# A change to a kernel

A Trainium2 kernel in Tile for eight cores. Each change is traced through the code before it is run; then its result is given, and at the end why.

## The inputs

From the reference program:

~~~python
kernel_name = 'mk_xattn_ffn_d1_seqx_r4_842b16'
~~~

The reference program's inputs, by name, type and shape, before any split over the cores:

~~~text
x: bfloat16 [8, 512, 256]
ctx_1024: bfloat16 [8, 512, 256]
L0_xattn_wq: bfloat16 [256, 256]
L0_xattn_bq: bfloat16 [256]
L0_xattn_wk: bfloat16 [256, 256]
L0_xattn_bk: bfloat16 [256]
L0_xattn_wv: bfloat16 [256, 256]
L0_xattn_bv: bfloat16 [256]
L0_xattn_wo: bfloat16 [256, 256]
L0_xattn_bo: bfloat16 [256]
L0_ffn_Wg: bfloat16 [256, 8]
L0_ffn_bg: bfloat16 [8]
L0_ffn_W1: bfloat16 [8, 256, 512]
L0_ffn_b1: bfloat16 [8, 512]
L0_ffn_W2: bfloat16 [8, 512, 256]
L0_ffn_b2: bfloat16 [8, 256]
~~~

## The kernel

This version passes the check below. Lines that stand in the diff are not repeated here, as marked.

~~~python
import ml_dtypes
import numpy as np
import concourse.bass as bass
import concourse.tile as tile
from concourse import mybir
BF = mybir.dt.bfloat16
F32 = mybir.dt.float32
# ... lines 8 to 122 stand in the diff
                for o in range(2):
                    nc.tensor.transpose(pt[:, kb, o * 128 : (o + 1) * 128], w_sb[k][:, o, kb * 128 : (kb + 1) * 128], ident)
            if k in "qk":
                o_ap, i_ap = dst[:, :, :, 0:16], pt[:].rearrange("p k (h d) -> p k h d", d=16)
            else:
                o_ap, i_ap = dst[:], pt[:]
            if eng is nc.scalar:
# ... lines 130 to 163 stand in the diff
                for kb in range(2):
                    nc.tensor.matmul(p_[:, ti, :], lhsT=ctxT[:, kb, t * 128 : (t + 1) * 128], rhs=wvT[:, kb, :], start=kb == 0, stop=kb == 1)
            nc.vector.tensor_tensor(
                out=vaug[:, 2 * t2 : 2 * t2 + 2, :, 0:16],
                in0=p_[:].rearrange("p t (h d) -> p t h d", d=16),
# ... lines 169 to 193 stand in the diff
            for qb in range(4):
                for g in range(4):
                    for j in range(4):
                        p_ = psM((128, T))
                        nc.tensor.matmul(
                            p_[:], lhsT=qT[32 * j : 32 * j + 32, g, qb * 128 : (qb + 1) * 128],
                            rhs=kT[32 * j : 32 * j + 32, g, :], start=True, stop=True,
                        )
                        nc.vector.tensor_reduce(out=mneg[:, qb, j, g : g + 1], in_=p_[:], axis=AX.X, op=ALU.max)
            nc.vector.tensor_scalar(out=mnb[:], in0=mneg[:], scalar1=-1.0, scalar2=None, op0=ALU.mult)
            for j in range(4):
                p_ = psM((4, T), BF)
                for qb in range(4):
                    nc.tensor.transpose(p_[:, qb * 128 : (qb + 1) * 128], mnb[:, qb, j, :], ident)
                mT = wk.tile([4, T], BF, name="mT")
# ... lines 209 to 346 stand in the diff
~~~

## The check

Each version is built for the chip and then run in the instruction-level simulator with its race detector on. The run must end, and the outputs must be finite and agree with the reference within bounds. A version can fail by a data race, a semaphore race, a deadlock, NaN or inf, wrong values, a read of memory that it has not written, or a refusal by the build. The simulator fills memory that was never written with NaN and refuses most reads of bytes that still belong to an earlier tile. Tile gives a tile its slot at its first write; tiles of one tag take their slots in the order in which the code first writes them, while other ready work may be reordered; a deadlock over slots is found when the kernel is built.

## Change 1, to the kernel above

~~~diff
--- before.py
+++ after.py
@@ -8,115 +8,114 @@
 ACT = mybir.ActivationFunctionType
 ALU = mybir.AluOpType
 AX = mybir.AxisListType
+ET = mybir.EngineType
 NH, DH, D, T, E, HID = 16, 16, 256, 512, 8, 512
-NCH = 2
-QC = T // NCH
-NQB = QC // 128
+NC = 4
 SAFE = 64.0
 def input_shard_spec():
     ax = ("core_a", "core_b", "hbm")
     return {"x": (ax, None, None), "ctx_1024": (ax, None, None)}
 def _consts():
-    c = np.zeros((128, 128 + 64), np.float32)
+    c = np.zeros((128, 128 + 128 + 128), np.float32)
     c[:, :128] = np.eye(128)
-    for g in range(4):
-        for j in range(4):
-            c[32 * j : 32 * j + 16, 128 + g * 16 + 4 * g + j] = 1.0
+    for j in range(4):
+        c[32 * j + 16, 128 + 32 * j : 128 + 32 * j + 32] = 1.0
+        for g in range(4):
+            c[32 * j : 32 * j + 16, 256 + 32 * g + j] = 1.0
     return c.astype(ml_dtypes.bfloat16)
 def kernel(tc: tile.TileContext, ins: dict, outs: list) -> None:
     nc = tc.nc
     out = outs[0]
     consts_d = nc.inline_tensor(_consts(), name="kconsts")
     nc.scalar.preload_act_table_set("natural_log_exp_and_others")
+    gd = [nc.dram_tensor(f"gdram{c}", [E, 128], BF) for c in range(NC)]
     with (
         tc.sbuf_pool(name="res", bufs=1) as res,
         tc.sbuf_pool(name="pt", bufs=6) as ptp,
         tc.sbuf_pool(name="wk", bufs=2) as wk,
         tc.psum_pool(name="ps", bufs=2) as ps,
+        tc.manual_schedule(engines={ET.PE, ET.Activation}),
     ):
         def psS(dt=F32, shape=(128, 2, 512)):
-            return ps.tile(list(shape), dt, tag="s", name="s")
+            return ps.tile(list(shape), dt, tag="s", name="s", bufs=3)
         def psM(shape, dt=F32):
-            return ps.tile(list(shape), dt, tag="m", name="m")
+            return ps.tile(list(shape), dt, tag="m", name="m", bufs=2)
         x_sb = res.tile([128, 4, D], BF, name="x_sb")
         ctx_sb = res.tile([128, 4, D], BF, name="ctx_sb")
         w_sb = {k: res.tile([128, 2, D], BF, name="w_" + k) for k in "qkvo"}
-        cst = res.tile([128, 192], BF, name="cst")
+        cst = res.tile([128, 384], BF, name="cst")
         b1r = res.tile([32, 128], BF, name="b1r")
         bqr = res.tile([4, 128], BF, name="bqr")
         bkr = res.tile([4, 128], BF, name="bkr")
         bv_bc = res.tile([128, D], BF, name="bv_bc")
-        bo_bc = res.tile([128, D], BF, name="bo_bc")
         bg_bc = res.tile([128, E], BF, name="bg_bc")
         wg_sb = res.tile([128, 2, E], BF, name="wg_sb")
-        b2_sb = res.tile([E, D], BF, name="b2_sb")
+        b2_sb = res.tile([128, D], BF, name="b2_sb")
         w1_sb = res.tile([128, 2 * E, HID], BF, name="w1_sb")
         w2_sb = res.tile([128, 4 * E, D], BF, name="w2_sb")
-        ident = cst[:, 0:128]
-        nc.sync.dma_start(out=ctx_sb[:], in_=ins["ctx_1024"][0].rearrange("(t p) d -> p t d", p=128))
-        nc.scalar.dma_start(out=x_sb[:], in_=ins["x"][0].rearrange("(t p) d -> p t d", p=128))
-        nc.gpsimd.dma_start(out=cst[:], in_=consts_d[:, :])
+        wqT = res.tile([128, 2, NH, 32], BF, name="wqT")
+        wkT = res.tile([128, 2, NH, 32], BF, name="wkT")
+        wvT = res.tile([128, 2, D], BF, name="wvT")
+        wop = res.tile([128, 2, NH, 32], BF, name="wop")
+        woT = res.tile([128, 4, D], BF, name="woT")
+        vaug = res.tile([128, 4, NH, 32], BF, name="vaug")
+        qT = res.tile([128, 4, T], BF, name="qT")
+        kT = res.tile([128, 4, T], BF, name="kT")
+        ident, sel, blk = cst[:, 0:128], cst[:, 128:256], cst[:, 256:384]
+        xv = ins["x"][0].rearrange("(t p) d -> p t d", p=128)
         def wload(eng, k):
             eng.dma_start(out=w_sb[k][:], in_=ins["L0_xattn_w" + k].rearrange("(o p) i -> p o i", p=128))
-        wload(nc.sync, "k")
-        wload(nc.scalar, "q")
-        wload(nc.sync, "v")
         nc.gpsimd.memset(bqr[:], 0.0)
         nc.gpsimd.memset(bkr[:], 0.0)
         nc.gpsimd.memset(bkr[:].rearrange("g (j d) -> g j d", d=32)[:, :, 16:17], 1.0)
+        nc.scalar.dma_start(out=x_sb[:, 0:1, :], in_=xv[:, 0:1, :])
+        nc.sync.dma_start(out=cst[:], in_=consts_d[:, :])
+        nc.sync.dma_start(out=ctx_sb[:], in_=ins["ctx_1024"][0].rearrange("(t p) d -> p t d", p=128))
+        wload(nc.scalar, "k")
+        wload(nc.sync, "q")
         nc.gpsimd.dma_start(out=bqr[:].rearrange("g (j d) -> g j d", d=32)[:, :, 0:16], in_=ins["L0_xattn_bq"].rearrange("(g j d) -> g j d", g=4, j=4))
         nc.gpsimd.dma_start(out=bkr[:].rearrange("g (j d) -> g j d", d=32)[:, :, 0:16], in_=ins["L0_xattn_bk"].rearrange("(g j d) -> g j d", g=4, j=4))
+        wload(nc.scalar, "v")
+        nc.sync.dma_start(out=x_sb[:, 1:4, :], in_=xv[:, 1:4, :])
+        nc.gpsimd.dma_start(out=bv_bc[:], in_=ins["L0_xattn_bv"][:].partition_broadcast(128))
         nc.sync.dma_start(out=b1r[:], in_=ins["L0_ffn_b1"].rearrange("e (h p) -> (e h) p", p=128))
-        nc.gpsimd.dma_start(out=bv_bc[:], in_=ins["L0_xattn_bv"][:].partition_broadcast(128))
         wload(nc.sync, "o")
-        nc.gpsimd.dma_start(out=bo_bc[:], in_=ins["L0_xattn_bo"][:].partition_broadcast(128))
         nc.gpsimd.dma_start(out=bg_bc[:], in_=ins["L0_ffn_bg"][:].partition_broadcast(128))
         nc.sync.dma_start(out=wg_sb[:], in_=ins["L0_ffn_Wg"].rearrange("(k p) e -> p k e", p=128))
-        nc.sync.dma_start(out=b2_sb[:], in_=ins["L0_ffn_b2"][:, :])
         w1v = ins["L0_ffn_W1"].rearrange("e (k p) h -> p (e k) h", p=128)
         w2v = ins["L0_ffn_W2"].rearrange("e (h p) d -> p (e h) d", p=128)
         for i in range(2):
             nc.sync.dma_start(out=w1_sb[:, 8 * i : 8 * i + 8, :], in_=w1v[:, 8 * i : 8 * i + 8, :])
+        for i in range(2):
             nc.sync.dma_start(out=w2_sb[:, 16 * i : 16 * i + 16, :], in_=w2v[:, 16 * i : 16 * i + 16, :])
-        wqT = res.tile([128, 2, NH, 32], BF, name="wqT")
-        wkT = res.tile([128, 2, NH, 32], BF, name="wkT")
-        wvT = res.tile([128, 2, D], BF, name="wvT")
-        woT = res.tile([128, 2, D], BF, name="woT")
-        vaug = res.tile([128, 4, NH, 17], BF, name="vaug")
-        nc.gpsimd.memset(wkT[:], 0.0)
+        cpw = res.tile([128, 8], F32, name="cpw")
+        cex = res.tile([128, 8], F32, name="cex")
+        iot = res.tile([128, E], F32, name="iot")
+        onec = res.tile([128, 1], BF, name="onec")
+        gTs = res.tile([128, NC, 128], BF, name="gTs")
+        gpad = res.tile([128, NC, 128], BF, name="gpad")
+        nc.vector.memset(wkT[:], 0.0)
+        nc.vector.memset(cpw[:], -0.5)
         nc.gpsimd.memset(wqT[:], 0.0)
-        nc.gpsimd.memset(vaug[:, :, :, 16:17], 1.0)
-        def layernorm(src, nb, tagp):
-            st = wk.tile([128, nb, 6], F32, name="st" + tagp)
-            mv = wk.tile([128, nb, 2], F32, name="mv" + tagp)
-            rs = wk.tile([128, nb], F32, name="rs" + tagp)
-            xn = wk.tile([128, nb, D], BF, name="xn" + tagp)
-            for b in range(nb):
-                nc.vector.bn_stats(out=st[:, b, :], in_=src[:, b, :])
-            for b in range(nb):
-                nc.vector.bn_aggr(out=mv[:, b, :], in_=st[:, b, :])
-            ve = wk.tile([128, nb], F32, name="ve" + tagp)
-            nc.vector.tensor_scalar(out=ve[:], in0=mv[:, :, 1], scalar1=1e-5, scalar2=None, op0=ALU.add)
-            nc.scalar.activation(out=rs[:], in_=ve[:], func=ACT.Ln)
-            nc.scalar.activation(out=rs[:], in_=rs[:], func=ACT.Exp, scale=-0.5)
-            for b in range(nb):
-                nc.vector.tensor_scalar(
-                    out=xn[:, b, :], in0=src[:, b, :], scalar1=mv[:, b, 0:1], scalar2=rs[:, b : b + 1],
-                    op0=ALU.subtract, op1=ALU.mult,
-                )
-            return xn
-        def transpose_tok(src, nb, eng, name, pool):
-            dst = pool.tile([128, 2, nb * 128], BF, name=name)
-            pt = psM((128, 2, nb * 128), BF)
-            for k in range(2):
-                for b in range(nb):
-                    nc.tensor.transpose(pt[:, k, b * 128 : (b + 1) * 128], src[:, b, k * 128 : (k + 1) * 128], ident)
-            if eng is nc.scalar:
-                nc.scalar.copy(out=dst[:], in_=pt[:])
-            else:
-                nc.vector.tensor_copy(out=dst[:], in_=pt[:])
-            return dst
-        ctxT = transpose_tok(ctx_sb, 4, nc.scalar, "ctxT", res)
+        nc.gpsimd.memset(vaug[:, :, :, 16:32], 1.0)
+        nc.gpsimd.memset(wop[:], 0.0)
+        nc.gpsimd.memset(cex[:], float(np.e))
+        nc.gpsimd.memset(b2_sb[:], 0.0)
+        nc.gpsimd.memset(gpad[:], 0.0)
+        nc.gpsimd.memset(onec[:], 1.0)
+        for e in range(E):
+            nc.gpsimd.memset(iot[:, e : e + 1], float(e))
+        nc.sync.dma_start(out=b2_sb[0:E, :], in_=ins["L0_ffn_b2"][:, :])
+        def ln_rows(src, dst, tg):
+            st = wk.tile([128, 6], F32, name="st" + tg)
+            mv = wk.tile([128, 2], F32, name="mv" + tg)
+            ve = wk.tile([128, 1], F32, name="ve" + tg)
+            rs = wk.tile([128, 1], F32, name="rs" + tg)
+            nc.vector.bn_stats(out=st[:], in_=src)
+            nc.vector.bn_aggr(out=mv[:], in_=st[:])
+            nc.vector.tensor_scalar(out=ve[:], in0=mv[:, 1:2], scalar1=1e-5, scalar2=None, op0=ALU.add)
+            nc.gpsimd.tensor_tensor(out=rs[:], in0=ve[:], in1=cpw[:, 0:1], op=ALU.pow)
+            nc.vector.tensor_scalar(out=dst, in0=src, scalar1=mv[:, 0:1], scalar2=rs[:, 0:1], op0=ALU.subtract, op1=ALU.mult)
         def wtrans(k, dst, eng):
             pt = psM((128, 2, D), BF)
             for kb in range(2):
@@ -130,34 +129,35 @@
                 nc.scalar.copy(out=o_ap, in_=i_ap)
             else:
                 nc.vector.tensor_copy(out=o_ap, in_=i_ap)
-        wtrans("k", wkT, nc.scalar)
-        xn = layernorm(x_sb, 4, "1")
-        wtrans("q", wqT, nc.scalar)
-        wtrans("v", wvT, nc.scalar)
-        bpt = psM((128, 40), BF)
-        nc.tensor.transpose(bpt[:, 0:32], b1r[:], ident[0:32, 0:32])
-        nc.tensor.transpose(bpt[:, 32:36], bqr[:], ident[0:4, 0:4])
-        nc.tensor.transpose(bpt[:, 36:40], bkr[:], ident[0:4, 0:4])
+        xn = res.tile([128, 4, D], BF, name="xn")
+        xnT = res.tile([128, 2, T], BF, name="xnT")
+        ctxT = res.tile([128, 2, T], BF, name="ctxT")
         bT = res.tile([128, 40], F32, name="bT")
-        nc.vector.tensor_copy(out=bT[:], in_=bpt[:])
-        xnT = transpose_tok(xn, 4, nc.vector, "xnT", res)
-        qT = res.tile([128, 4, T], BF, name="qT")
-        kT = res.tile([128, 4, T], BF, name="kT")
-        def qkproj(wT, src, dst, boff):
-            wv_ = wT[:].rearrange("p k h d -> p k (h d)")
-            for g2 in range(2):
-                p_ = psS()
-                for gi in range(2):
-                    g = 2 * g2 + gi
-                    for kb in range(2):
-                        nc.tensor.matmul(p_[:, gi, :], lhsT=wv_[:, kb, g * 128 : (g + 1) * 128], rhs=src[:, kb, :], start=kb == 0, stop=kb == 1)
-                    if gi == 0:
-                        nc.vector.tensor_scalar(out=dst[:, g, :], in0=p_[:, gi, :], scalar1=bT[:, boff + g : boff + g + 1], scalar2=None, op0=ALU.add)
-                    else:
-                        nc.scalar.activation(out=dst[:, g, :], in_=p_[:, gi, :], func=ACT.Identity, bias=bT[:, boff + g : boff + g + 1])
-        qkproj(wkT, ctxT, kT, 36)
-        qkproj(wqT, xnT, qT, 32)
-        for t2 in range(2):
+        wqv = wqT[:].rearrange("p k h d -> p k (h d)")
+        wkv = wkT[:].rearrange("p k h d -> p k (h d)")
+        def q_trans(c):
+            pt = psM((128, 2, 128), BF)
+            for k in range(2):
+                nc.tensor.transpose(pt[:, k, :], xn[:, c, k * 128 : (k + 1) * 128], ident)
+            nc.vector.tensor_copy(out=xnT[:, :, c * 128 : (c + 1) * 128], in_=pt[:])
+        def q_proj(c):
+            p_ = psM((128, 4, 128))
+            for g in range(4):
+                for kb in range(2):
+                    nc.tensor.matmul(p_[:, g, :], lhsT=wqv[:, kb, g * 128 : (g + 1) * 128], rhs=xnT[:, kb, c * 128 : (c + 1) * 128], start=kb == 0, stop=kb == 1)
+            nc.vector.tensor_tensor(
+                out=qT[:, :, c * 128 : (c + 1) * 128], in0=p_[:],
+                in1=bT[:, 32:36].rearrange("p (g o) -> p g o", o=1).to_broadcast([128, 4, 128]), op=ALU.add,
+            )
+        def k_proj(g, eng):
+            p_ = psM((128, T))
+            for kb in range(2):
+                nc.tensor.matmul(p_[:], lhsT=wkv[:, kb, g * 128 : (g + 1) * 128], rhs=ctxT[:, kb, :], start=kb == 0, stop=kb == 1)
+            if eng is nc.vector:
+                nc.vector.tensor_scalar(out=kT[:, g, :], in0=p_[:], scalar1=bT[:, 36 + g : 37 + g], scalar2=None, op0=ALU.add)
+            else:
+                nc.scalar.activation(out=kT[:, g, :], in_=p_[:], func=ACT.Identity, bias=bT[:, 36 + g : 37 + g])
+        def v_proj(t2):
             p_ = psM((128, 2, D))
             for ti in range(2):
                 t = 2 * t2 + ti
@@ -169,25 +169,203 @@
                 in1=bv_bc[:].rearrange("p (o h d) -> p o h d", o=1, d=16).to_broadcast([128, 2, NH, DH]),
                 op=ALU.add,
             )
-        wtrans("o", woT, nc.vector)
+        def bias_trans():
+            bpt = psM((128, 40), BF)
+            nc.tensor.transpose(bpt[:, 32:36], bqr[:], ident[0:4, 0:4])
+            nc.tensor.transpose(bpt[:, 36:40], bkr[:], ident[0:4, 0:4])
+            nc.tensor.transpose(bpt[:, 0:32], b1r[:], ident[0:32, 0:32])
+            nc.vector.tensor_copy(out=bT[:], in_=bpt[:])
+        def wo_prep():
+            for o in range(2):
+                pt = psM((128, 4, 128), BF)
+                for g in range(4):
+                    nc.tensor.transpose(pt[:, g, :], wop[:, o, 4 * g : 4 * g + 4, :].rearrange("p h d -> p (h d)"), ident)
+                nc.vector.tensor_copy(out=woT[:, :, o * 128 : (o + 1) * 128], in_=pt[:])
+            nc.sync.dma_start(out=woT[16:17, 0, :], in_=ins["L0_xattn_bo"].rearrange("(o d) -> o d", o=1))
+        def S(i):
+            c, g = divmod(i, 4)
+            ss = [psS(), psS()]
+            for kb in range(4):
+                for j in range(4):
+                    nc.tensor.matmul(
+                        ss[j // 2][:, j % 2, kb * 128 : (kb + 1) * 128],
+                        lhsT=kT[32 * j : 32 * j + 32, g, kb * 128 : (kb + 1) * 128],
+                        rhs=qT[32 * j : 32 * j + 32, g, c * 128 : (c + 1) * 128],
+                        start=True, stop=True,
+                    )
+            return ss
+        def EXP(s_):
+            pt = ptp.tile([128, 2, 4, 128], BF, name="pt")
+            nc.scalar.activation(out=pt[:].rearrange("p a b q -> p a (b q)"), in_=s_[:], func=ACT.Exp, scale=0.25)
+            return pt
+        U = [res.tile([128, 4, 128], BF, name=f"U{c}") for c in range(NC)]
+        def PV(i, pts):
+            c, g = divmod(i, 4)
+            pv = psM((128, 128))
+            for kb in range(4):
+                for j in range(4):
+                    nc.tensor.matmul(
+                        pv[32 * j : 32 * j + 32, :], lhsT=vaug[:, kb, 4 * g + j, :], rhs=pts[j // 2][:, j % 2, kb, :],
+                        start=kb == 0, stop=kb == 3,
+                    )
+            nc.vector.tensor_copy(out=U[c][:, g, :], in_=pv[:])
+        x1 = [res.tile([128, D], F32, name=f"x1_{c}") for c in range(NC)]
+        xn2T = [res.tile([128, 2, 128], BF, name=f"xn2T{c}") for c in range(NC)]
+        ha = [res.tile([128, E, 4, 128], BF, name=f"ha{c}") for c in range(NC)]
+        G = [res.tile([128, E, 128], BF, name=f"G{c}") for c in range(NC)]
+        attnT = [res.tile([128, 4, 128], BF, name=f"attnT{c}") for c in range(NC)]
+        xn2 = [res.tile([128, D], BF, name=f"xn2_{c}") for c in range(NC)]
+        def ch_sel(c):
+            z = psM((128, 512))
+            nc.tensor.matmul(z[:], lhsT=sel, rhs=U[c][:].rearrange("p g q -> p (g q)"), start=True, stop=True)
+            nc.vector.tensor_tensor(out=attnT[c][:].rearrange("p g q -> p (g q)"), in0=U[c][:].rearrange("p g q -> p (g q)"), in1=z[:], op=ALU.divide)
+        def ch_out(c):
+            p_ = psM((128, D))
+            for g in range(4):
+                nc.tensor.matmul(p_[:], lhsT=attnT[c][:, g, :], rhs=woT[:, g, :], start=g == 0, stop=g == 3)
+            nc.vector.tensor_tensor(out=x1[c][:], in0=p_[:], in1=x_sb[:, c, :], op=ALU.add)
+            ln_rows(x1[c][:], xn2[c][:], "2")
+        def ch_tr(c):
+            pt = psM((128, 2, 128), BF)
+            for k in range(2):
+                nc.tensor.transpose(pt[:, k, :], xn2[c][:, k * 128 : (k + 1) * 128], ident)
+            nc.vector.tensor_copy(out=xn2T[c][:], in_=pt[:])
+        def ch_lg(c):
+            lg = psM((128, E))
+            for kb in range(2):
+                nc.tensor.matmul(lg[:], lhsT=xn2T[c][:, kb, :], rhs=wg_sb[:, kb, :], start=kb == 0, stop=kb == 1)
+            z = wk.tile([128, E], F32, name="z")
+            nc.vector.tensor_tensor(out=z[:], in0=lg[:], in1=bg_bc[:], op=ALU.add)
+            m8 = wk.tile([128, 8], F32, name="m8")
+            ix = wk.tile([128, 8], mybir.dt.uint32, name="ix")
+            nc.vector.max(out=m8[:], in_=z[:])
+            nc.vector.max_index(out=ix[:], in_max=m8[:], in_values=z[:])
+            P = nc.gpsimd
+            zs = wk.tile([128, E], F32, name="zs")
+            P.tensor_scalar(out=zs[:], in0=z[:], scalar1=m8[:, 0:1], scalar2=0.2, op0=ALU.subtract, op1=ALU.mult)
+            pr = wk.tile([128, E], F32, name="pr")
+            P.tensor_tensor(out=pr[:], in0=cex[:], in1=zs[:], op=ALU.pow)
+            ixf = wk.tile([128, 2], F32, name="ixf")
+            P.tensor_copy(out=ixf[:], in_=ix[:, 0:2])
+            mk = wk.tile([128, E], F32, name="mk")
+            mk2 = wk.tile([128, E], F32, name="mk2")
+            P.tensor_scalar(out=mk[:], in0=iot[:], scalar1=ixf[:, 0:1], scalar2=None, op0=ALU.is_equal)
+            P.tensor_scalar(out=mk2[:], in0=iot[:], scalar1=ixf[:, 1:2], scalar2=None, op0=ALU.is_equal)
+            P.tensor_tensor(out=mk[:], in0=mk[:], in1=mk2[:], op=ALU.add)
+            ssum = wk.tile([128, 1], F32, name="ssum")
+            nc.vector.tensor_reduce(out=ssum[:], in_=pr[:], axis=AX.X, op=ALU.add)
+            pm = wk.tile([128, E], F32, name="pm")
+            P.tensor_tensor(out=pm[:], in0=pr[:], in1=mk[:], op=ALU.mult)
+            den = wk.tile([128, 1], F32, name="den")
+            nc.vector.tensor_reduce(out=den[:], in_=pm[:], axis=AX.X, op=ALU.add)
+            nc.vector.scalar_tensor_tensor(out=den[:], in0=ssum[:], scalar=1e-9, in1=den[:], op0=ALU.mult, op1=ALU.add)
+            P.tensor_tensor(out=gpad[:, c, 0:E], in0=pm[:], in1=den[:, 0:1].to_broadcast([128, E]), op=ALU.divide)
+        def ch_gt(c):
+            gp = psM((128, 128), BF)
+            nc.tensor.transpose(gp[:], gpad[:, c, :], ident)
+            nc.vector.tensor_copy(out=gTs[:, c, :], in_=gp[:])
+            nc.sync.dma_start(out=gd[c][:, :], in_=gTs[0:E, c, :])
+            nc.sync.dma_start(out=G[c][:], in_=gd[c][:, :].partition_broadcast(128))
+        def w1_unit(c, e, pool):
+            hp = pool((128, 4, 128)) if pool is psM else psS()[:, 0, :].rearrange("p (h q) -> p h q", h=4)
+            for hb in range(4):
+                for kb in range(2):
+                    nc.tensor.matmul(hp[:, hb, :], lhsT=w1_sb[:, 2 * e + kb, hb * 128 : (hb + 1) * 128], rhs=xn2T[c][:, kb, :], start=kb == 0, stop=kb == 1)
+            nc.vector.tensor_tensor(
+                out=ha[c][:, e], in0=hp[:] if pool is psM else hp,
+                in1=bT[:, 4 * e : 4 * e + 4].rearrange("p (h o) -> p h o", o=1).to_broadcast([128, 4, 128]), op=ALU.add,
+            )
         sq = res.tile([128, 2, 4, T], BF, name="sq")
-        nc.gpsimd.tensor_tensor(out=sq[:, 0], in0=qT[:], in1=qT[:], op=ALU.mult)
-        nc.vector.tensor_tensor(out=sq[:, 1], in0=kT[:], in1=kT[:], op=ALU.mult)
-        n2 = psS()
-        for i in range(2):
+        def guard_sq():
+            nc.gpsimd.tensor_tensor(out=sq[:, 1], in0=kT[:], in1=kT[:], op=ALU.mult)
+            nc.gpsimd.tensor_tensor(out=sq[:, 0], in0=qT[:], in1=qT[:], op=ALU.mult)
+        mxt = res.tile([128, 2], F32, name="mxt")
+        def guard_n2(i):
+            n2 = psM((128, T))
             for g in range(4):
-                nc.tensor.matmul(n2[0:16, i, :], lhsT=cst[:, 128 + 16 * g : 144 + 16 * g], rhs=sq[:, i, g, :], start=g == 0, stop=g == 3)
-        mx = res.tile([16, 2], F32, name="mx")
-        nc.vector.tensor_reduce(out=mx[:], in_=n2[0:16], axis=AX.X, op=ALU.max)
-        fl = res.tile([16, 1], BF, name="fl")
-        nc.vector.tensor_scalar(out=fl[:], in0=mx[:, 0:1], scalar1=mx[:, 1:2], scalar2=float((4 * SAFE) ** 2), op0=ALU.mult, op1=ALU.is_gt)
-        ones = res.tile([16, 1], BF, name="ones")
-        nc.vector.memset(ones[:], 1.0)
-        fp = psM((1, 1))
-        nc.tensor.matmul(fp[:], lhsT=fl[:], rhs=ones[:], start=True, stop=True)
+                nc.tensor.matmul(n2[32 * g : 32 * g + 32, :], lhsT=blk[:, 32 * g : 32 * g + 32], rhs=sq[:, i, g, :], start=True, stop=True)
+            nc.vector.tensor_reduce(out=mxt[:, i : i + 1], in_=n2[:], axis=AX.X, op=ALU.max)
         fi = res.tile([1, 1], mybir.dt.int32, name="fi")
-        nc.vector.tensor_copy(out=fi[:], in_=fp[:])
-        flag = nc.values_load(fi[0:1, 0:1], min_val=0, max_val=16)
+        def guard_flag():
+            fl = res.tile([128, 1], BF, name="fl")
+            nc.vector.tensor_scalar(out=fl[:], in0=mxt[:, 0:1], scalar1=mxt[:, 1:2], scalar2=float((4 * SAFE) ** 2), op0=ALU.mult, op1=ALU.is_gt)
+            fp = psM((1, 1))
+            nc.tensor.matmul(fp[:], lhsT=fl[:], rhs=onec[:], start=True, stop=True)
+            nc.vector.tensor_copy(out=fi[:], in_=fp[:])
+        wtrans("k", wkT, nc.scalar)
+        for t2 in range(2):
+            pt = psS(BF, (128, 2, 256))
+            for k in range(2):
+                for b in range(2):
+                    nc.tensor.transpose(pt[:, k, b * 128 : (b + 1) * 128], ctx_sb[:, 2 * t2 + b, k * 128 : (k + 1) * 128], ident)
+            if t2 == 0:
+                nc.scalar.copy(out=ctxT[:, :, 0:256], in_=pt[:])
+            else:
+                nc.vector.tensor_copy(out=ctxT[:, :, 256:512], in_=pt[:])
+        ln_rows(x_sb[:, 0, :], xn[:, 0, :], "1")
+        wtrans("q", wqT, nc.scalar)
+        bias_trans()
+        q_trans(0)
+        k_proj(0, nc.scalar)
+        q_proj(0)
+        nxt = S(0)
+        wtrans("v", wvT, nc.vector)
+        k_proj(1, nc.vector)
+        for c in range(1, 4):
+            ln_rows(x_sb[:, c, :], xn[:, c, :], "1")
+        nc.gpsimd.tensor_copy(out=wop[:, :, :, 0:16], in_=w_sb["o"][:].rearrange("p o (h d) -> p o h d", d=16))
+        body = {}
+        def at(i, *fs):
+            body.setdefault(i, []).extend(fs)
+        at(0, lambda: v_proj(0), lambda: v_proj(1), lambda: k_proj(2, nc.vector))
+        at(1, lambda: k_proj(3, nc.vector), lambda: q_trans(1))
+        at(2, lambda: q_proj(1), lambda: q_trans(2))
+        at(3, lambda: q_proj(2), lambda: q_trans(3), lambda: q_proj(3))
+        at(4, lambda: wo_prep())
+        at(6, lambda: guard_n2(1))
+        at(9, lambda: guard_n2(0))
+        at(10, lambda: guard_flag())
+        spec = []
+        def att(i, *fs):
+            spec.append((i, fs))
+        for c in range(3):
+            b = 4 * c + 4
+            att(b, lambda c=c: ch_sel(c))
+            att(b + 1, lambda c=c: ch_out(c))
+            att(b + 3, lambda c=c: ch_tr(c), lambda c=c: ch_lg(c))
+            att(b + 5, lambda c=c: ch_gt(c))
+        w1s = {}
+        order = [(c, e) for c in range(4) for e in range(8)]
+        n_in = 0
+        for b in range(7, 16):
+            w1s[b] = order[n_in : n_in + 2]
+            n_in += 2
+        def attention(nxt, fillers):
+            prev = None
+            for i in range(16):
+                p0 = EXP(nxt[0])
+                n2 = S(i + 1) if i < 15 else None
+                p1 = EXP(nxt[1])
+                w = list(w1s.get(i, []))
+                if prev is not None:
+                    PV(i - 1, prev)
+                if fillers:
+                    for f in body.get(i, []):
+                        f()
+                if w:
+                    w1_unit(*w[0], psM)
+                for b, fs in spec:
+                    if b == i:
+                        for f in fs:
+                            f()
+                for ce in w[1:]:
+                    w1_unit(*ce, psM)
+                if i == 4 and fillers:
+                    guard_sq()
+                prev, nxt = (p0, p1), n2
+            PV(15, prev)
+        attention(nxt, True)
+        flag = nc.values_load(fi[0:1, 0:1], min_val=0, max_val=128)
         with tc.If(flag > 0):
             mneg = res.tile([128, 4, 4, 4], F32, name="mneg")
             mnb = res.tile([128, 4, 4, 4], BF, name="mnb")
@@ -209,138 +387,60 @@
                 nc.vector.tensor_copy(out=mT[:], in_=p_[:])
                 for g in range(4):
                     nc.sync.dma_start(out=qT[32 * j + 16 : 32 * j + 17, g, :], in_=mT[g : g + 1, :])
-        xb = res.tile([128, 4, D], F32, name="xb")
-        nc.gpsimd.tensor_tensor(out=xb[:], in0=x_sb[:], in1=bo_bc[:].rearrange("p (o d) -> p o d", o=1).to_broadcast([128, 4, D]), op=ALU.add)
-        x1s, xn2Ts, gates = [], [], []
-        for c in range(NCH):
-            attn = wk.tile([128, NQB, D], BF, name="attn")
-            for h8 in range(2):
-                pv = ps.tile([128, NQB, 8, 17], F32, tag="pv", name="pv")
-                for hp4 in range(4):
-                    hp = 4 * h8 + hp4
-                    g, j0 = hp // 2, 2 * (hp % 2)
-                    pts = []
-                    for u in range(2):
-                        s_ = psS()
-                        for kk in range(2):
-                            kb = 2 * u + kk
-                            for hi in range(2):
-                                r = 32 * (j0 + hi)
-                                nc.tensor.matmul(
-                                    s_[:, hi, kk * QC : (kk + 1) * QC],
-                                    lhsT=kT[r : r + 32, g, kb * 128 : (kb + 1) * 128],
-                                    rhs=qT[r : r + 32, g, c * QC : (c + 1) * QC],
-                                    start=True, stop=True,
-                                )
-                        pt = ptp.tile([128, 2, 2, QC], BF, name="pt")
-                        nc.scalar.activation(out=pt[:].rearrange("p a b q -> p a (b q)"), in_=s_[:], func=ACT.Exp, scale=0.25)
-                        pts.append(pt)
-                    for hi in range(2):
-                        hh = 2 * hp4 + hi
-                        for qb in range(NQB):
-                            for kb in range(4):
-                                nc.tensor.matmul(
-                                    pv[:, qb, hh, :],
-                                    lhsT=pts[kb // 2][:, hi, kb % 2, qb * 128 : (qb + 1) * 128],
-                                    rhs=vaug[:, kb, 8 * h8 + hh, :],
-                                    start=kb == 0, stop=kb == 3,
-                                )
-                rc = wk.tile([128, NQB, 8], F32, name="rc")
-                nc.vector.reciprocal(out=rc[:], in_=pv[:, :, :, 16])
-                nc.vector.tensor_tensor(
-                    out=attn[:].rearrange("p b (h d) -> p b h d", d=16)[:, :, 8 * h8 : 8 * h8 + 8, :],
-                    in0=pv[:, :, :, 0:16],
-                    in1=rc[:].rearrange("p b (h o) -> p b h o", o=1).to_broadcast([128, NQB, 8, 16]),
-                    op=ALU.mult,
+            attention(S(0), False)
+        rest = order[n_in:]
+        done = 0
+        rg = [list(range(8))]
+        every = [res.tile([128, 8, D], BF, name=f"every{c}") for c in range(NC)]
+        mine = [res.tile([128, D], BF, name=f"mine{c}") for c in range(NC)]
+        def gelu(c, e2):
+            hT = ptp.tile([128, 2, 4, 128], BF, name="hT")
+            nc.scalar.activation(out=hT[:].rearrange("p a b q -> p (a b q)"), in_=ha[c][:, 2 * e2 : 2 * e2 + 2].rearrange("p a b q -> p (a b q)"), func=ACT.Gelu)
+            hg = ptp.tile([128, 2, 4, 128], BF, name="hg")
+            for a in range(2):
+                eng = nc.gpsimd if (a == 1 and e2 % 4 != 3) else nc.vector
+                eng.tensor_tensor(
+                    out=hg[:, a], in0=hT[:, a],
+                    in1=G[c][:, 2 * e2 + a, :].rearrange("p (o q) -> p o q", o=1).to_broadcast([128, 4, 128]), op=ALU.mult,
                 )
-            attnT = transpose_tok(attn, NQB, nc.vector, "attnT", wk)
-            p_ = psM((128, NQB, D))
-            for qb in range(NQB):
-                for cb in range(2):
-                    nc.tensor.matmul(p_[:, qb, :], lhsT=attnT[:, cb, qb * 128 : (qb + 1) * 128], rhs=woT[:, cb, :], start=cb == 0, stop=cb == 1)
-            x1 = res.tile([128, NQB, D], F32, name=f"x1_{c}")
-            nc.vector.tensor_tensor(out=x1[:], in0=p_[:], in1=xb[:, c * NQB : (c + 1) * NQB, :], op=ALU.add)
-            xn2 = layernorm(x1, NQB, "2")
-            xn2T = transpose_tok(xn2, NQB, nc.vector, f"xn2T_{c}", res)
-            lg = psM((128, NQB, E))
-            for qb in range(NQB):
-                for kb in range(2):
-                    nc.tensor.matmul(lg[:, qb, :], lhsT=xn2T[:, kb, qb * 128 : (qb + 1) * 128], rhs=wg_sb[:, kb, :], start=kb == 0, stop=kb == 1)
-            z = wk.tile([128, NQB, E], F32, name="z")
-            nc.vector.tensor_tensor(out=z[:], in0=lg[:], in1=bg_bc[:].rearrange("p (o e) -> p o e", o=1).to_broadcast([128, NQB, E]), op=ALU.add)
-            m8 = wk.tile([128, NQB, 8], F32, name="m8")
-            ix = wk.tile([128, NQB, 8], mybir.dt.uint32, name="ix")
-            for qb in range(NQB):
-                nc.vector.max(out=m8[:, qb, :], in_=z[:, qb, :])
-                nc.vector.max_index(out=ix[:, qb, :], in_max=m8[:, qb, :], in_values=z[:, qb, :])
-            zs = wk.tile([128, NQB, E], F32, name="zs")
-            nc.vector.tensor_tensor(out=zs[:], in0=z[:], in1=m8[:, :, 0:1].to_broadcast([128, NQB, E]), op=ALU.subtract)
-            pr = wk.tile([128, NQB, E], F32, name="pr")
-            nc.scalar.activation(out=pr[:], in_=zs[:], func=ACT.Exp, scale=0.2)
-            ssum = wk.tile([128, NQB], F32, name="ssum")
-            nc.vector.tensor_reduce(out=ssum[:], in_=pr[:], axis=AX.X, op=ALU.add)
-            ixf = wk.tile([128, NQB, 2], F32, name="ixf")
-            nc.vector.tensor_copy(out=ixf[:], in_=ix[:, :, 0:2])
-            mk = wk.tile([128, NQB, E], F32, name="mk")
-            mk2 = wk.tile([128, NQB, E], F32, name="mk2")
-            if c == 0:
-                iot = res.tile([128, E], F32, name="iot")
-                for e in range(E):
-                    nc.gpsimd.memset(iot[:, e : e + 1], float(e))
-            iob = iot[:].rearrange("p (o e) -> p o e", o=1).to_broadcast([128, NQB, E])
-            nc.vector.tensor_tensor(out=mk[:], in0=iob, in1=ixf[:, :, 0:1].to_broadcast([128, NQB, E]), op=ALU.is_equal)
-            nc.vector.tensor_tensor(out=mk2[:], in0=iob, in1=ixf[:, :, 1:2].to_broadcast([128, NQB, E]), op=ALU.is_equal)
-            nc.vector.tensor_tensor(out=mk[:], in0=mk[:], in1=mk2[:], op=ALU.add)
-            nc.vector.tensor_tensor(out=pr[:], in0=pr[:], in1=mk[:], op=ALU.mult)
-            den = wk.tile([128, NQB], F32, name="den")
-            nc.vector.tensor_reduce(out=den[:], in_=pr[:], axis=AX.X, op=ALU.add)
-            nc.vector.scalar_tensor_tensor(out=den[:], in0=ssum[:], scalar=1e-9, in1=den[:], op0=ALU.mult, op1=ALU.add)
-            nc.vector.reciprocal(out=den[:], in_=den[:])
-            gt = res.tile([128, NQB, E], F32, name=f"gt_{c}")
-            nc.vector.tensor_tensor(out=gt[:], in0=pr[:], in1=den[:].rearrange("p (b o) -> p b o", o=1).to_broadcast([128, NQB, E]), op=ALU.mult)
-            gb = wk.tile([128, NQB, E], BF, name="gb")
-            nc.vector.tensor_copy(out=gb[:], in_=gt[:])
-            gp = psM((E, NQB * 128), BF)
-            for qb in range(NQB):
-                nc.tensor.transpose(gp[:, qb * 128 : (qb + 1) * 128], gb[:, qb, :], ident)
-            gT = wk.tile([E, NQB * 128], BF, name="gT")
-            nc.vector.tensor_copy(out=gT[:], in_=gp[:])
-            b2p = psM((128, NQB, D))
-            for qb in range(NQB):
-                nc.tensor.matmul(b2p[:, qb, :], lhsT=gT[:, qb * 128 : (qb + 1) * 128], rhs=b2_sb[:], start=True, stop=True)
-            nc.vector.tensor_tensor(out=x1[:], in0=b2p[:], in1=x1[:], op=ALU.add)
-            x1s.append(x1)
-            xn2Ts.append(xn2T)
-            gates.append(gt)
-        rg = [list(range(8))]
-        for c in range(NCH):
-            x1, xn2T, gt = x1s[c], xn2Ts[c], gates[c]
-            mine = res.tile([128, NQB, D], BF, name=f"mine{c}")
-            for e in range(E):
-                hps = ps.tile([128, 4, QC], F32, tag="s", name="s")
+            return hg
+        ys = {}
+        def w2(c, e2, hg):
+            if e2 == 0:
+                ys[c] = psS()[:, 0, 0:D]
+                nc.tensor.matmul(ys[c], lhsT=gTs[:, c, :], rhs=b2_sb[:], start=True, stop=False)
+            for a in range(2):
                 for hb in range(4):
-                    for kb in range(2):
-                        nc.tensor.matmul(hps[:, hb, :], lhsT=w1_sb[:, 2 * e + kb, hb * 128 : (hb + 1) * 128], rhs=xn2T[:, kb, :], start=kb == 0, stop=kb == 1)
-                ha = wk.tile([128, 4, QC], BF, name="ha")
-                nc.vector.tensor_tensor(
-                    out=ha[:], in0=hps[:], in1=bT[:, 4 * e : 4 * e + 4].rearrange("p (h o) -> p h o", o=1).to_broadcast([128, 4, QC]), op=ALU.add
-                )
-                hT = wk.tile([128, 4, QC], BF, name="hT")
-                nc.scalar.activation(out=hT[:], in_=ha[:], func=ACT.Gelu)
-                yp = psM((128, NQB, D))
-                for qb in range(NQB):
-                    for hb in range(4):
-                        nc.tensor.matmul(yp[:, qb, :], lhsT=hT[:, hb, qb * 128 : (qb + 1) * 128], rhs=w2_sb[:, 4 * e + hb, :], start=hb == 0, stop=hb == 3)
-                dst = mine if e == E - 1 else x1
-                for qb in range(NQB):
-                    nc.vector.scalar_tensor_tensor(out=dst[:, qb, :], in0=yp[:, qb, :], scalar=gt[:, qb, e : e + 1], in1=x1[:, qb, :], op0=ALU.mult, op1=ALU.add)
-            every = res.tile([128, 8, NQB * D], BF, name=f"every{c}")
-            with tc.collective(replica_groups=rg, shared_outs=[every[:]], sems=1) as cc:
+                    nc.tensor.matmul(ys[c], lhsT=hg[:, a, hb, :], rhs=w2_sb[:, 4 * (2 * e2 + a) + hb, :], start=False, stop=(e2 == 3 and a == 1 and hb == 3))
+        def fin(c):
+            nc.vector.tensor_tensor(out=mine[c][:], in0=ys[c], in1=x1[c][:], op=ALU.add)
+            with tc.collective(replica_groups=rg, shared_outs=[every[c][:]], sems=1) as cc:
                 (recv,) = cc.sems
-                inc = cc.remote_dma_broadcast_einops(every[:], mine[:].rearrange("p b d -> p (b d)"), remote_sem=recv, repeat="R p f -> S p R f")
-                cc.wait_inc(recv, inc, acquire=[every[:]])
-            ov = out.rearrange("r (c b p) d -> c b p r d", c=NCH, b=NQB)
-            ev = every[:].rearrange("p r (b d) -> p r b d", d=D)
-            for b in range(NQB):
-                eng = nc.sync if b % 2 == 0 else nc.scalar
-                eng.dma_start(out=ov[c, b], in_=ev[:, :, b, :])
+                inc = cc.remote_dma_broadcast_einops(every[c][:], mine[c][:], remote_sem=recv, repeat="R p f -> S p R f")
+                cc.wait_inc(recv, inc, acquire=[every[c][:]])
+            nc.sync.dma_start(out=out[:, c * 128 : (c + 1) * 128, :].rearrange("r p d -> p r d"), in_=every[c][:])
+        hgs = {(c, e2): gelu(c, e2) for c in range(2) for e2 in range(0)}
+        rest2 = [x for x in rest if x[0] == 2]
+        rest3 = [x for x in rest if x[0] == 3]
+        w1_unit(*rest2[0], psM)
+        ch_sel(3)
+        for ce in rest2[1:2]:
+            w1_unit(*ce, psM)
+        ch_out(3)
+        for ce in rest2[2:6]:
+            w1_unit(*ce, psM)
+        ch_tr(3)
+        ch_lg(3)
+        seq = [(c, e2) for c in range(NC) for e2 in range(4)]
+        r3 = list(rest3)
+        for n, (c, e2) in enumerate(seq):
+            hg = gelu(c, e2)
+            w2(c, e2, hg)
+            if n == 2:
+                ch_gt(2) if False else None
+            if n >= 1 and r3:
+                w1_unit(*r3.pop(0), psM)
+            if n == 4:
+                ch_gt(3)
+            if e2 == 3:
+                fin(c)
~~~

### Trace

1. Hunks in diff order.
- Head: `NC = 4`, consts widened to 384 columns (`sel`, `blk`), four DRAM tensors `gd`, and `manual_schedule` for PE and Activation. Tag `s` gets bufs=3 and tag `m` bufs=2.
- Loads: resident tiles, DMA order, memsets, `b2_sb` of 128 rows, `ln_rows` with a GpSimd `pow`.
- Helpers: `q_trans`, `q_proj`, `k_proj`, `v_proj`, `bias_trans`, `wo_prep`.
- Attention: `S`, `EXP`, `PV`, the `ch_*` chain, `w1_unit`, the guard, and the tables `body`, `spec` and `w1s`.
- Tail: `attention(S(0), False)` under the If, `gelu`, `w2`, `fin`, one collective per chunk.

2. PSUM space. An `s` tile is 2 x 512 x 4 = 4096 B, two banks; three slots take six. The largest `m` tile is one bank; two slots take two. Six plus two is eight, exactly 16 KiB.

3. SBUF space. Large tiles per partition: `w1_sb` 16, `w2_sb` 16, `ha` 32, `G` 8, `every` 16, `sq` 8, `qT` and `kT` 8, and the three tags of `ptp` 36 KiB. The other resident tiles come to about 50 KiB. The total is near 195 KiB against about 208 usable, so the distance exceeds 5 KiB.

4. Do the row tiles of `S` meet in one bank? The write is `ss[j // 2][:, j % 2, ...]`, so j=0 and j=1 fill the two banks of `ss[0]`, and j=2 and j=3 those of `ss[1]`. Each row tile has its own bank, so the two-row-tile collision of the Trainium skill's PSUM page is avoided. In `PV`, j selects partitions `32 * j` of one bank, four different quadrants, so each `start=kb == 0` clears only its own bits.

5. Can the `s` slots lock up under the fixed PE order? `S(0)` takes two slots. At i=0, `EXP(nxt[0])` stands before `S(1)` on ACT; the first tile of `S(1)` takes the third slot, and the second waits for that EXP, whose inputs are already written. At i=1 the same happens one slot on. At i=15 there is no new `S`. No cycle appears.

6. Operands. `ch_sel` has U in SBUF and `z` in PSUM, one PSUM input. `q_proj`, `ch_out` and `w1_unit` likewise have one. The GpSimd operations in `ch_lg` read `z`, `m8`, `ix`, `cex` and `iot`, all SBUF. `sel` picks row 32j+16 of U, which comes from the ones that `memset(vaug[:, :, :, 16:32], 1.0)` wrote, so the divisor is the softmax sum.

7. Does every `ch_*` step run before its readers? For c=0, b = 4: `ch_sel(0)` at 4, `ch_out(0)` at 5, `ch_tr(0)` and `ch_lg(0)` at 7, `ch_gt(0)` at 9. For c=1, b = 8: 8, 9, 11, 13. For c=2, b = 12: 12, 13, 15, and `ch_gt(2)` at b + 5 = 17.

8. Is entry 17 ever reached? The loop is `for i in range(16)` and runs a closure only on `if b == i`, so i stops at 15. The second call of `attention` has the same range. In the tail the other mention is `ch_gt(2) if False else None`, which gives None. `ch_gt(3)` is called at n == 4; nothing calls `ch_gt(2)`.

9. What reads its products? `ch_gt` is the only writer of `G[c]` and of `gTs[:, c, :]`. At n = 8, `seq[8]` is (2, 0): `gelu(2, 0)` has `in1=G[c][:, 2 * e2 + a, :]` with c=2, and `w2(2, 0, hg)` has `lhsT=gTs[:, c, :]`. No memset covers `G` or `gTs`; `gpad` is zeroed but is another tile. So both reads find bytes never written, on every schedule.

10. Where does `w1_unit` stand against `ch_tr`? The `w1s` loop gives b=7 the pair (0,0), (0,1); b=8 (0,2), (0,3); b=10 ends with (0,7); b=11 holds (1,0), (1,1); b=15 holds (2,0), (2,1). Inside an iteration the order is `w1_unit(*w[0], psM)`, then the `spec` closures, then `for ce in w[1:]`.

11. Does the first unit at i=7 find `xn2T[0]`? `w1_unit(0, 0)` issues matmuls with `rhs=xn2T[c][:, kb, :]`, c=0. The sole writer is `nc.vector.tensor_copy(out=xn2T[c][:], in_=pt[:])` in `ch_tr(0)`, which runs later in the same iteration, in `spec`. No earlier trip writes it. The read therefore precedes the first write in code order, and at that point the tile has no slot. The same holds for (1,0) against `ch_tr(1)` at 11 and for (2,0) against `ch_tr(2)` at 15.

12. Could scheduling save step 11? The matmul is traced before the copy, so dependence tracking makes the copy a write after that read, not its source. PE order is also held by `manual_schedule`. The read cannot legally move behind the copy. Whether the builder stops on the missing slot or the simulator reports the bytes is not shown by the printed lines.

13. The tail otherwise. Chunk 3: `ch_sel(3)`, `ch_out(3)`, `ch_tr(3)`, `ch_lg(3)` come before the `rest3` units, and `ch_gt(3)` at n=4 comes before (3, 0) at n=12. `rest3` has eight units and pops one per n from 1 to 8, so `ha[3]` is full before n=12. `rest2` holds (2,2) to (2,7), six units, all emitted by `rest2[2:6]`; `ha[2]` is complete apart from the early read feeding element 0.

14. `ys[c]` is one bank of an `s` tile with one opening `start=True` and then accumulating matmuls; at most a few are live in three slots. `fin` reads it before the next chunk needs more than the free slots. The DRAM hop through `gd` is written and read in order by dependence on the same tensor, and concerns only chunks 0, 1 and 3.

15. Weighing. Two faults of one kind are certain from the printed control flow. First, in the order of execution, comes the read of `xn2T[0]` at i=7, ahead of `ch_tr(0)`. Later comes the read of `G[2]` and `gTs[:, 2, :]`, whose writer sits at the unreachable index 17. Both are reads of memory not yet written. NaN reaching the output, or a refusal or slot deadlock at build, are lesser possibilities of the same cause. The forecast is failure by an unwritten read.

Verdict before the run: it reads memory that it has not written, or goes out of bounds (chance of passing: 3 in 100).

### Result

The version was refused by the build.

~~~text
AssertionError: tensor_tensor on nc.gpsimd: divide with in0 dt.float32, in1 dt.float32 and out dt.bfloat16 has no Pool-engine datapath: with a floating-point out the Pool engine runs only pow, or add, subtract and mult on floating-point inputs (neuron-cc: NCC_IBIR766 "the Pool engine only supports pow/add/subtract/mult for float TensorTensor", or NCC_IXCG966 / NCC_IXCG083 when in0 is a 32- or 64-bit integer); use nc.vector.tensor_tensor
~~~

## Trying a fix

The message refuses a `tensor_tensor` on `nc.gpsimd` whose op is divide, with two float32 inputs and a bfloat16 output. The change added `P = nc.gpsimd` in `ch_lg` and ends it with a divide of `pm` by `den`, both F32, into `gpad`, which is BF. The other printed divide, in `ch_sel`, is on `nc.vector`; the Pool operations before this one are not named. The repair needs an engine that divides, so only this line moves to `nc.vector`, all its operands being in SBUF. Two faults that the refusal hides are mended too. Steps 10 and 11 hold: `w1_unit(*w[0], psM)` reads `xn2T` before `ch_tr` writes it, at 7, 11 and 15, so all units follow the closures. Steps 8 and 9 hold: nothing calls `ch_gt(2)`, so the tail calls it at n == 2.

~~~diff
--- before.py
+++ after.py
@@ -260,5 +260,5 @@
             nc.vector.tensor_reduce(out=den[:], in_=pm[:], axis=AX.X, op=ALU.add)
             nc.vector.scalar_tensor_tensor(out=den[:], in0=ssum[:], scalar=1e-9, in1=den[:], op0=ALU.mult, op1=ALU.add)
-            P.tensor_tensor(out=gpad[:, c, 0:E], in0=pm[:], in1=den[:, 0:1].to_broadcast([128, E]), op=ALU.divide)
+            nc.vector.tensor_tensor(out=gpad[:, c, 0:E], in0=pm[:], in1=den[:, 0:1].to_broadcast([128, E]), op=ALU.divide)
         def ch_gt(c):
             gp = psM((128, 128), BF)
@@ -353,11 +353,9 @@
                     for f in body.get(i, []):
                         f()
-                if w:
-                    w1_unit(*w[0], psM)
                 for b, fs in spec:
                     if b == i:
                         for f in fs:
                             f()
-                for ce in w[1:]:
+                for ce in w:
                     w1_unit(*ce, psM)
                 if i == 4 and fillers:
@@ -438,5 +436,5 @@
             w2(c, e2, hg)
             if n == 2:
-                ch_gt(2) if False else None
+                ch_gt(2)
             if n >= 1 and r3:
                 w1_unit(*r3.pop(0), psM)
~~~

The Vector engine already runs a divide in `ch_sel`, and the new one has no PSUM input. Each `ch_tr` now precedes its units, and `G[2]` and `gTs[:, 2, :]` are written at n == 2, before n == 8 reads them. No tag is added, so the space totals stay. The remaining risk lies in parts that the refused build never reached: the attention under `tc.If`, the hop through `gd` and four collectives. A pass is somewhat likelier than not. Chance of passing: 68 in 100.

The patched version stopped with an error in the simulator.

~~~text
concourse.bass_interp.WorkerFailure: Worker process crashed during simulation: 1 (exit code 1), 2 (exit code 1), 3 (exit code 1), 4 (exit code 1), 5 (exit code 1), 6 (exit code 1), 7 (exit code 1), 8 (exit code 1)
Worker 1 raised NotImplementedError: DVE TensorTensor wait:S[PE_88]>=248 out=[dt.bfloat16@attnT0_202_set:[[512, 128], [1, 512]]] in=[dt.bfloat16@U0_182_set:[[512, 128], [1, 512]], dt.float32@m_582_set:[[512, 128], [1, 512]]] op=AluOpType.divide  update:S[DVE_88]++1 layer=timed_kernel: divide has no VectorE implementation on trn2 (neuron-cc rejects it); use GpSimd
(The other workers' errors are in this exception's `raised`, and on stderr.)
~~~

### A second try, on top of the first

The first try named the refused line rightly, but its patch fell short: it took the Vector engine as able to divide, because `ch_sel` did so. The build now ends and the simulator stops. Worker 1's line names `attnT0`, `U0` and an `m` tile, so it is `ch_sel(0)`, called at i = 4, not yet the line in `ch_lg`. It says that divide has no VectorE implementation on trn2. Its advice to use GpSimd cannot serve here: `z` is in PSUM, which the Trainium skill's PSUM page closes to GpSimd, and the first message refused a Pool divide with float output. Both divides came with the change. The repair needs supported operations: `nc.vector.reciprocal`, which the version before the change used, then a multiply. No other printed line divides. The sums' reciprocal goes to an F32 tile in SBUF, and `den` is inverted in place.

~~~diff
--- before.py
+++ after.py
@@ -219,5 +219,7 @@
             z = psM((128, 512))
             nc.tensor.matmul(z[:], lhsT=sel, rhs=U[c][:].rearrange("p g q -> p (g q)"), start=True, stop=True)
-            nc.vector.tensor_tensor(out=attnT[c][:].rearrange("p g q -> p (g q)"), in0=U[c][:].rearrange("p g q -> p (g q)"), in1=z[:], op=ALU.divide)
+            rz = wk.tile([128, 512], F32, name="rz")
+            nc.vector.reciprocal(out=rz[:], in_=z[:])
+            nc.vector.tensor_tensor(out=attnT[c][:].rearrange("p g q -> p (g q)"), in0=U[c][:].rearrange("p g q -> p (g q)"), in1=rz[:], op=ALU.mult)
         def ch_out(c):
             p_ = psM((128, D))
@@ -260,5 +262,6 @@
             nc.vector.tensor_reduce(out=den[:], in_=pm[:], axis=AX.X, op=ALU.add)
             nc.vector.scalar_tensor_tensor(out=den[:], in0=ssum[:], scalar=1e-9, in1=den[:], op0=ALU.mult, op1=ALU.add)
-            nc.vector.tensor_tensor(out=gpad[:, c, 0:E], in0=pm[:], in1=den[:, 0:1].to_broadcast([128, E]), op=ALU.divide)
+            nc.vector.reciprocal(out=den[:], in_=den[:])
+            nc.vector.tensor_tensor(out=gpad[:, c, 0:E], in0=pm[:], in1=den[:, 0:1].to_broadcast([128, E]), op=ALU.mult)
         def ch_gt(c):
             gp = psM((128, 128), BF)
~~~

Both quotients become a reciprocal and a product, operations that the passing kernel ran on the Vector engine. `sel` fills every row of `z` with a positive sum of exponentials, so no reciprocal is infinite. The tile `rz` takes 2 KiB in each of two slots, 4 KiB added to about 195 of 208. What remains is that the run stopped at chunk 0: later Pool operations, the `gd` hop, the Gelu tail and the collectives are still unproven. Chance of passing: 77 in 100.

The patched version passed the check.

The last run confirms that a reciprocal and a product pass where both divides failed; nothing was run on a chip. The patch cures the refused operations. The first try's forecast, "The Vector engine already runs a divide in `ch_sel`", was false: no version had run it. The reordering and `ch_gt(2)` were not tested alone. The first units at i=7, 8, 9, 11, 12, 13 and 15 give up their place before the closures; moving it at 7, 11 and 15 would do.

## Why change 1 failed

Two rules decide the case, and both come from the messages. With a floating-point output, a Pool `tensor_tensor` has no divide. VectorE has none on trn2 either, and the build does not stop that one: the simulator does. The second message's advice to use GpSimd therefore does not hold for these operands.

Before the change, the softmax scale and the gates were each a `nc.vector.reciprocal` followed by a multiply, so neither rule was touched. The patched version returns to that form inside the new chunk chain. The values are the same quotients up to rounding.

A third rule covers the reads found in the trace: a tile's writer has to stand before its reader in the code, since a copy traced later is ordered after the read and cannot feed it. For `G[2]` and `gTs[:, 2, :]` no writer is called at all. No run reported these reads.

On a chip. The build refuses this version, so no program exists and nothing reaches a chip.

The trace in hindsight. Step 6 went wrong twice. It passed the Pool operations of `ch_lg` because their operands lie "all SBUF", and its list left out `pm` and `den`. It also passed the divide of `ch_sel` on its count of one PSUM input, which is right but does not settle whether VectorE can divide. Both times it tested the memory and not `op=ALU.divide`. The first message's advice, `nc.vector.tensor_tensor`, did not show the second fault; that took a run in the simulator.

Step 15 ranked two unwritten reads first, but a refusal of an operation at build comes before any simulated read. It named a refusal at build only as a lesser outcome of the same cause, while the refusal had a cause of its own. The code tracing in steps 8 to 11 holds, but no run shows what the check says of either read: both were mended before a version was first simulated. The patched version has neither. Step 12 rightly left open which tool would report.

Step 13 miscounted one slice: `rest2[2:6]` emits four of the six units, and `rest2[0]` and `rest2[1:2]` emit the other two, so its conclusion that all six are emitted still stands.

To carry over. When a change adds or moves elementwise float work, check each `tensor_tensor` by its engine, ALU operation and dtypes as well as its memory. By these messages, a Pool one with a floating-point output runs only pow, add, subtract and mult, and VectorE has no divide on trn2, so a float quotient can be written as a Vector reciprocal and a multiply, as here. Rank a build refusal ahead of faults that need the program to be simulated, and when a message recommends another engine, check that engine too.
